# A change to a kernel

A Trainium2 kernel in raw Bass. Each change is traced through the code before it is run; then its result is given, and at the end why.

## The inputs

The reference program's inputs, by name, type and shape:

~~~text
L0_attn_x: float32 [16, 512, 128]
L0_attn_W_in: float32 [128, 512]
L0_attn_W_xp: float32 [256, 129]
L0_attn_W_B: float32 [64, 256]
L0_attn_W_C: float32 [64, 256]
L0_attn_W_out: float32 [256, 128]
L0_attn_D: float32 [256]
L0_attn_A_log: float32 []
L0_ffn_Wg: float32 [8, 128]
L0_ffn_ln_scale: float32 [8, 128]
L0_ffn_ln_bias: float32 [8, 128]
L0_ffn_W1: float32 [8, 128, 32]
L0_ffn_b1: float32 [8, 32]
L0_ffn_W2: float32 [8, 32, 128]
L0_ffn_b2: float32 [8, 128]
L1_attn_Wq: float32 [1024, 128]
L1_attn_Wk: float32 [1024, 128]
L1_attn_Wv: float32 [128, 128]
L1_attn_Wdl: float32 [192, 128]
L1_attn_Wdt: float32 [16, 128]
L1_attn_Wout: float32 [128, 128]
L1_attn_A_log: float32 [16]
L1_attn_dt_bias: float32 [16]
L1_attn_Lp: float32 [16, 12]
L1_attn_ln_g: float32 [128]
L1_attn_ln_b: float32 [128]
L1_ffn_wf: float32 [128, 128]
L1_ffn_uf: float32 [128, 128]
L1_ffn_bf: float32 [128]
L1_ffn_wi: float32 [128, 128]
L1_ffn_ui: float32 [128, 128]
L1_ffn_bi: float32 [128]
L1_ffn_wc: float32 [128, 128]
L1_ffn_uc: float32 [128, 128]
L1_ffn_bc: float32 [128]
L1_ffn_wo: float32 [128, 128]
L1_ffn_uo: float32 [128, 128]
L1_ffn_bo: float32 [128]
L1_ffn_in_c: float32 [128]
~~~

## The kernel

This version passes the check below. Parts that the changes do not touch are left out, as marked.

~~~python
import numpy as np
B, T, D = 16, 512, 128
TILES = T // 128
INNER, STATE = 256, 64
E, HID = 8, 32
H, HS, HD = 16, 64, 8
LEVELS = 10
CHUNK = 32
NODES = 32
EPS = 1e-5
BIG = 1e30
def _weight_columns():
# ... lines 13 to 26 left out
def _offsets(columns):
    at, out = 0, {}
# ... lines 29 to 32 left out
def build(nc, x, weights, consts, out):
# ... lines 34 to 38 left out
    wat, wwidth = _offsets(_weight_columns())
    cat, cwidth = _offsets(_const_columns())
    with ExitStack() as ctx:
        def sb(name, cols, dt=fp32, rows=128):
            return ctx.enter_context(nc.sbuf_tensor(name, [rows, cols], dt))
# ... lines 44 to 48 left out
        W = sb("W", kept)
        K = sb("K", cwidth)
        def w(name, a=0, b=None, rows=128):
            at, width = wat[name]
# ... lines 53 to 55 left out
        def k(name, a=0, b=None, rows=128):
            at, width = cat[name]
            return K[0:rows, at + a:at + (width if b is None else b)]
        def tile(t, n, width=128):
            return t[:, n * width:(n + 1) * width]
# ... lines 61 to 66 left out
        GT = sb("GT", H * 128)
# ... lines 68 to 97 left out
        x1 = sb("x1", T)
# ... lines 99 to 105 left out
        xn1 = sb("xn1", T)
# ... lines 107 to 109 left out
        lam = sb("lam", TILES * 160)
        x1Th = sb("x1Th", T, fp32r)
        x1Tl = sb("x1Tl", T, fp32r)
        cgt = sb("cgt", 64)
# ... lines 114 to 120 stand in the diff
        lam_own = sb("lam_own", 64 * 6)
        member = sb("member", NODES)
        left_t = sb("left_t", 128)
# ... lines 124 to 126 left out
        vp = sb("vp", 2048)
        vbd = sb("vbd", TILES * 512)
        rs = sb("rs", 2048)
        ms = sb("ms", 2048)
        nodes = ms
        yt, ytT, ob = rs[:, 0:T], rs[:, T:2 * T], skip
        tf, ti, tg = ms[:, 0:T], ms[:, T:2 * T], rs[:, 3 * T:4 * T]
# ... lines 134 to 136 left out
        cell = sb("cell", T)
        hx_dram = nc.dram_tensor("hx_scratch", (B, 128, T), fp32, kind="Internal").ap()
        res_dram = nc.dram_tensor("res_scratch", (B, 128, T), fp32, kind="Internal").ap()
        res = sb("res", T)
        WQ, WK = w("Wq"), w("Wk")
        POOL_ADDS = 9
        spare = sb("spare", 2 * T)
# ... lines 144 to 152 stand in the diff
        names = """ident_loaded front_loaded products_loaded consts_loaded heads_loaded loaded folded setup_ps setup_ev bias_ready G_ps G_ready Gh_ready Gl_ready gates_xh_ready gates_xl_ready
            x_loaded st0_ready mv0_ready ln0_steps r0_ready vr_steps q0_ready rr_ready xn_ready xh_ready
            xnT_ps xhT_ps xnT_ready xhT_ready logit_ps top1_steps ohT_ready delta_ps sp0_steps delta_ready decay0_ready
# ... lines 156 to 160 left out
            lev_diff lev_neg e4_ready alpha_steps beta_ready vp_ready r_ps r_copied m_ps m_copied
            gx_ps gx_copied cgrow_ready diff_ready diff_abs decay_ready own_steps lamx_ready nodes_ready nodesT_ready
            s_ps lam_ps dlam_ready w_ready vbd_zero vbd_ready y1_ps ym_ready y2_ps lev_ps lev_ready levsum_ready
            yt_ready ytT_ps ytT_ready wo_ps ob_ready st2_ready mv2_ready ln2_ready r2_ready n_ready
            res_init skip_ready ng_ready res_ready res_stored f_ps i_ps g_ps tf_ready ti_ready tg_ready ig_ready c_ready
            cp_ps cp_ready end_loaded0 end_loaded1 end_loaded2 end_sum end_tanh end_add end_pool_add end_stored""".split()
        R = {n: sem(n) for n in names}
        def later(i, n=0):
            return not (isinstance(i, int) and i == 0 and n == 0)
        def view(ap, spec, **sizes):
            return ap.rearrange(spec, **sizes)
        def spread(ap, shape):
            return ap.broadcast_to(shape)
# ... lines 174 to 183 left out
        def _(sp):
            def first():
                load_x(0)
                heads, rest, front = wat["Wq"][0], cat["sel6"][0], wat["Wvdw"][0]
                sp.dma_start(K[:, 0:rest], consts[:, 0:rest]).then_inc(R["ident_loaded"], 16)
                sp.dma_start(W[:, 0:front], weights[:, 0:front]).then_inc(R["front_loaded"], 16)
                sp.dma_start(gx[:, 0:heads - kept], weights[:, kept:heads]).then_inc(R["products_loaded"], 16)
                sp.dma_start(K[:, rest:cwidth], consts[:, rest:cwidth]).then_inc(R["consts_loaded"], 16)
                sp.dma_start(gx[:, heads - kept:wwidth - kept], weights[:, heads:wwidth]).then_inc(R["heads_loaded"], 16)
                sp.dma_start(W[:, front:kept], weights[:, front:kept]).then_inc(R["loaded"], 16)
            def load_x(j):
                if later(j):
                    sp.wait_ge(R["x1_ready"], j)
# ... lines 197 to 201 left out
            def store_hx(i):
                sp.wait_ge(R["vdw_ready"], 4 * i + 4)
                sp.dma_start(view(row(hx_dram, i), "p (k d) -> p k d", d=D),
                             view(vdw[:, :], "p (k c) -> p k c", k=TILES)[:, :, 304:432]).then_inc(R["hx_stored"], 16)
            def store_res(i):
                sp.wait_ge(R["res_ready"], i + 1)
                sp.dma_start(row(res_dram, i), res[:, :]).then_inc(R["res_stored"], 16)
            def load(group, hx, rs):
                for b in range(*hx):
                    sp.dma_start(end_hx[b], row(hx_dram, b)).then_inc(R[f"end_loaded{group}"], 16)
                for b in range(*rs):
                    sp.dma_start(end_res[b], row(res_dram, b)).then_inc(R[f"end_loaded{group}"], 16)
# ... lines 214 to 219 left out
            def store(b, end_view, src):
                sp.dma_start(view(out[b], "(k p) d -> p k d", p=128)[:, end_view], view(src, "p (k d) -> p k d", d=D)[:, end_view])\
                    .then_inc(R["end_stored"], 16)
            def last():
                sp.wait_ge(R["res_stored"], 16 * (B - 2))
                sp.wait_ge(R["hx_stored"], 16 * (B - 1))
# ... lines 226 to 236 stand in the diff
                    store(b, whole, end_hx[b])
                for b in range(POOL_ADDS, B - 1):
                    sp.wait_ge(R["end_add"], b + 1 - POOL_ADDS)
                    store(b, whole, end_hx[b])
                for half in range(2):
                    sp.wait_ge(R["end_add"], B - POOL_ADDS + 1 + half)
                    store(B - 1, slice(2 * half, 2 * half + 2), end_hx[B - 1])
                sp.wait_ge(R["end_stored"], 16 * (B + 1))
            schedule(sp, first, stages, last)
        @block.tensor
        def _(pe):
            def delta_weights():
                pe.wait_ge(R["front_loaded"], 16)
                pe.wait_ge(R["products_loaded"], 16)
                for q in range(2):
                    mm = pe.matmul(P1[1][:, 0:128], w("WinT", 128 * q, 128 * q + 128),
                                   spread(w("wdelta", q, q + 1), [128, 128]), start=(q == 0), stop=(q == 1))
# ... lines 254 to 274 left out
            def fold_heads(order, m):
                bank = (0, 1, 3, 4)[order % 4]
# ... lines 277 to 285 left out
                for a in range(4):
                    h = 4 * g + a
                    rows, cols = slice(HS * (h // 8), HS * (h // 8) + HS), slice(D * (h % 8), D * (h % 8) + D)
# ... lines 289 to 339 left out
            def logits(j):
# ... lines 341 to 345 left out
                pe.matmul(P0[2][0:32, :], w("WgT"), xnT[:, :], start=True, stop=True).then_inc(R["logit_ps"], 1)
            def deltas(j):
                pe.matmul(P0[0][:, :], Mdelta[:, :], xnT[:, :], start=True, stop=True).then_inc(R["delta_ps"], 1)
            def project(j, bank, free, value, lhs, done):
                pe.wait_ge(R[free], value)
                pe.matmul(P0[bank][:, :], lhs, xnT[:, :], start=True, stop=True).then_inc(R[done], 1)
# ... lines 352 to 398 left out
            def values(j):
                pe.wait_ge(R["x1T_ready"], j + 1)
                for n, free in enumerate(("dlam_ready", "ym_ready", "yt_ready", "x1Th_ready")):
                    if n == 0 and not later(j):
                        pe.wait_ge(R["G_ready"], 8)
                    if n == 3:
                        pe.wait_ge(R[free], j + 1)
                    elif later(j):
                        pe.wait_ge(R[free], 4 * j)
                    pe.matmul(P1[(2 + n) % 5][:, 0:VDW], tile(x1T, n), w("Wvdw"), start=True, stop=True)\
                        .then_inc(R["vdw_ps"], 1)
            def heads(i, a, b):
                for h in range(a, b):
                    if h < 4:
                        pe.wait_ge(R["vdw_ready"], 4 * i + h + 1)
                    else:
                        pe.wait_ge(R["gx_copied"], 16 * i + h - 2)
                    if h == 0:
                        pe.wait_ge(R["x1Tl_ready"], i + 1)
                    if not later(i) and h % 8 == 0:
                        pe.wait_ge(R["Gl_ready"], h // 8 + 1)
                    pe.matmul(head_bank(h)[:, :], tile(Gl, h), x1Th[:, :], start=True, stop=False)
                    pe.matmul(head_bank(h)[:, :], tile(Gh, h), x1Tl[:, :], start=False, stop=False)
                    pe.matmul(head_bank(h)[:, :], tile(Gh, h), x1Th[:, :], start=False, stop=True).then_inc(R["gx_ps"], 1)
            def running_sums(i):
# ... lines 424 to 426 left out
                for n in range(1, TILES):
                    mm = pe.matmul(P1[2][:, H * n:64], spread(ones[:, 0:1], [128, 128]), g[:, 0:64 - H * n],
                                   start=False, stop=(n == TILES - 1))
                mm.then_inc(R["cgT_ps"], 1)
            def left_ends(i):
# ... lines 432 to 434 left out
                pe.matmul(P1[2][:, 192:224], k("sel_last"),
                          view(cgt[:, :], "p (a b h) -> p a b h", a=2, b=2)[:, :, 0, :], start=True, stop=True)
                pe.matmul(P1[2][:, 224:240], k("sel_last"), cgt[:, 16:32], start=True, stop=True)\
# ... lines 438 to 456 stand in the diff
                    pe.wait_ge(R["G_ready"], 8)
                for g in range(4):
                    if g == 3:
                        pe.wait_ge(R["m_copied"], 4 * i + 1)
                    bank = P1[(4, 0, 3, 4)[g]]
                    for a in range(4):
                        h = 4 * g + a
                        mm = pe.matmul(bank[:, 120 * a:120 * a + 120], tile(GT, h),
                                       view(rs[:, 0:1920], "p (n c) -> p n c", c=128)[:, :, HD * h:HD * h + HD],
                                       start=True, stop=True)
                    mm.then_inc(R["m_ps"], 1)
            def pair_scores(i, n):
                if n == 0:
                    if later(i):
                        pe.wait_ge(R["ob_ready"], i)
                    pe.wait_ge(R["gx_copied"], 16 * i + 16)
                else:
                    pe.wait_ge(R["w_ready"], 4 * i + n)
                for c in range(4):
                    mm = pe.matmul(P1[1][32 * c:32 * c + 32, :], x1T[:, 128 * n + 32 * c:128 * n + 32 * c + 32],
                                   view(gx[:, :], "p (h t) -> p h t", h=H)[:, :, 128 * n + 32 * c:128 * n + 32 * c + 32],
                                   start=True, stop=True)
                mm.then_inc(R["s_ps"], 1)
# ... lines 480 to 486 left out
            def levels(i, n):
                pe.wait_ge(R["m_copied"], 4 * i + 4)
                if n > 0:
                    pe.wait_ge(R["lev_ready"], 4 * i + n)
                node = lambda a: tile(ms, a)
# ... lines 492 to 499 stand in the diff
            def chunk_values(i, n):
                if n > 0:
# ... lines 502 to 505 left out
                for g in range(4):
                    at = 512 * n + 128 * g
                    mm = pe.matmul(tile(P1[3], g), pair[:, at:at + 128], vbd[:, at:at + 128], start=True, stop=True)
# ... lines 509 to 529 left out
            def recurrence(i, j, n):
                if n == 0:
                    pe.wait_ge(*((R["c_ready"], i) if later(i) else (R["gates_xl_ready"], 1)))
                    if j is None:
                        pe.wait_ge(R["x1Tl_ready"], i + 1)
                free, done = ("g0_ready", "g1_ready", "x1_ready")[n], ("f_ps", "i_ps", "g_ps")[n]
                pe.wait_ge(R[free], B if j is None else j + 1)
                pe.matmul(P0[n][:, :], tile(gates_xl, n), x1Th[:, :], start=True, stop=False)
                pe.matmul(P0[n][:, :], tile(gates_xh, n), x1Tl[:, :], start=False, stop=False)
                pe.matmul(P0[n][:, :], tile(gates_xh, n), x1Th[:, :], start=False, stop=False)
                pe.matmul(P0[n][:, :], w("gates_c", 128 * n, 128 * n + 128), cell[:, :],
                          start=False, stop=True).then_inc(R[done], 1)
            def stages(i, j):
                if i is not None:
# ... lines 544 to 553 stand in the diff
                    logits(j)
                    deltas(j)
                if i is not None:
                    left_ends(i)
                    heads(i, 8, 12)
                if j is not None:
                    scan_x(j)
                if i is not None:
                    heads(i, 12, 14)
                if j is not None:
                    scan_b(j)
                if i is not None:
                    heads(i, 14, H)
# ... lines 567 to 607 left out
                if i is not None:
                    chunk_values(i, 3)
                    if j is not None:
                        recurrence(i, j, 0)
                        recurrence(i, j, 1)
                if j is not None:
                    turn_x1(j)
                if i is not None:
                    chunk_sums(i, 3)
                    if j is not None:
                        recurrence(i, j, 2)
# ... lines 619 to 623 left out
            def cell_out():
                pe.wait_ge(R["c_ready"], B)
                pe.wait_ge(R["tf_ready"], B)
                for n in range(TILES):
                    mm = pe.matmul(tile(P0[0], n), tile(cell, n), w("uo"), start=True, stop=True)
# ... lines 629 to 641 stand in the diff
                left_halves(i)
                pair_levels(i, 0)
                node_matrices(i)
# ... lines 645 to 658 left out
        def _(act):
# ... lines 660 to 665 left out
            def scan_weights():
                for n, dst in enumerate((MB, MC)):
                    act.wait_ge(R["setup_ps"], 4 + n)
                    act.activation(dst[:, :], P1[2 - n][:, 0:256], ACT.Copy).then_inc(R["setup_ev"], 1)
# ... lines 670 to 673 left out
            def heads_high_part():
                act.wait_ge(R["G_ready"], 4)
                for half in range(2):
                    act.activation(tile(Gh, half, 1024), tile(pair, half, 1024), ACT.Copy).then_inc(R["Gh_ready"], 1)
            def first():
# ... lines 679 to 686 left out
                act.activation(Mdelta[:, :], P1[1][:, 0:128], ACT.Copy).then_inc(R["setup_ev"], 1)
# ... lines 688 to 708 left out
                act.activation(gates_xh[:, :], w("gates_x"), ACT.Copy).then_inc(R["gates_xh_ready"], 1)
# ... lines 710 to 730 left out
            def turned_n(j):
# ... lines 732 to 734 left out
                act.activation(xnT[:, :], P0[0][:, :], ACT.Copy).then_inc(R["xnT_ready"], 1)
            def turned_h(j):
# ... lines 737 to 739 left out
                act.activation(xhT[:, :], P0[1][:, :], ACT.Copy).then_inc(R["xhT_ready"], 1)
            def delta(j):
# ... lines 742 to 744 left out
                act.activation(sp0[:, :], P0[0][:, :], ACT.Abs).then_inc(R["sp0_steps"], 1)
# ... lines 746 to 749 left out
            def decay(j):
                act.wait_ge(R["delta_ready"], j + 1)
                act.activation(decay0[:, :], decay0[:, :], ACT.Exp, scale=neg_a0[:, 0:1]).then_inc(R["decay0_ready"], 1)
            def xi_copy(j):
                if later(j):
                    act.wait_ge(R["yd1_ready"], j)
                for q, bank in ((0, 1), (1, 2)):
                    act.wait_ge(R[f"xi{q}_ps"], j + 1)
                    act.activation(tile(xi, q, T), P0[bank][:, :], ACT.Copy).then_inc(R[f"xi{q}_ready"], 1)
            def gate_tanh(j, q):
# ... lines 760 to 762 left out
                act.activation(tile(th, q, T), P0[1 + q][:, :], ACT.Tanh, scale=0.5).then_inc(R[f"th{q}_ready"], 1)
# ... lines 764 to 777 left out
            def turned1(i):
# ... lines 779 to 781 left out
                act.activation(x1T[:, :], P1[0][:, :], ACT.Copy).then_inc(R["x1T_ready"], 1)
            def high_part(i):
# ... lines 784 to 786 left out
                act.activation(x1Th[:, :], P1[0][:, :], ACT.Copy).then_inc(R["x1Th_ready"], 1)
            def values(i):
                if later(i):
                    act.wait_ge(R["vbd_ready"], i)
                if later(i):
                    act.wait_ge(R["vp_ready"], i)
# ... lines 793 to 798 left out
            def heads(i, a, b):
                for h in range(a, b):
                    if h == 0:
                        if later(i):
                            act.wait_ge(R["s_ps"], 4 * i)
                    act.wait_ge(R["gx_ps"], 16 * i + h + 1)
                    act.activation(tile(gx, h, T), head_bank(h)[:, :], ACT.Copy).then_inc(R["gx_copied"], 1)
# ... lines 806 to 812 left out
            def lam_logs(i):
                if later(i):
                    act.wait_ge(R["nodes_ready"], i)
                if later(i):
                    act.wait_ge(R["alpha_steps"], 2 * i)
                act.wait_ge(R["vdw_ready"], 4 * i + 4)
                act.activation(view(lam[:, :], "p (k c) -> p k c", k=TILES),
# ... lines 820 to 822 left out
                act.activation(lam[:, :], lam[:, :], ACT.Exp, scale=-1.0).then_inc(R["lam_steps"], 1)
                act.wait_ge(R["lam_steps"], 3 * i + 2)
                act.activation(lam[:, :], lam[:, :], ACT.Ln, bias=1.0).then_inc(R["lam_steps"], 1)
            def own_values(i):
# ... lines 827 to 830 left out
                for c in range(4):
                    p = slice(32 * c, 32 * c + 32)
                    cp = act.activation(view(vbd[p, :], "p (n g c v) -> p n g c v", n=TILES, g=4, c=4)[:, :, :, c],
                                        view(view(vdw[p, :], "p (n c) -> p n c", n=TILES)[:, :, 0:128],
                                             "p n (g v) -> p n g v", g=4), ACT.Copy)
# ... lines 836 to 841 stand in the diff
                    act.wait_ge(R["diff_ready"], 4 * i + n + 1)
                    act.activation(tile(pair, n, 512), tile(pair, n, 512), ACT.Abs).then_inc(R["diff_abs"], 1)
            def pair_decay(i):
# ... lines 845 to 847 left out
            def left_halves(i, a, b):
                if a == 0 and later(i):
                    act.wait_ge(R["m_ps"], 4 * i)
                    act.wait_ge(R["ob_ready"], i)
                    act.wait_ge(R["c_ready"], B if isinstance(i, int) else i)
# ... lines 853 to 859 stand in the diff
                for g in range(4):
                    act.wait_ge(R["m_ps"], 4 * i + g + 1)
                    src = view(P1[(4, 0, 3, 4)[g]][:, 0:480], "p (a n e) -> p a n e", a=4, e=HD)
                    dst = view(ms[:, 0:1920], "p (n g a e) -> p g a n e", g=4, a=4, e=HD)[:, g]
                    for a in range(4):
                        cp = act.activation(dst[:, a], src[:, a], ACT.Copy)
                    cp.then_inc(R["m_copied"], 1)
            def project_out(i):
                act.wait_ge(R["ytT_ps"], i + 1)
                act.activation(ytT[:, :], P1[1][:, :], ACT.Copy).then_inc(R["ytT_ready"], 1)
            def recurrence(i, n):
                ps, done = (("f_ps", "tf_ready"), ("i_ps", "ti_ready"), ("g_ps", "tg_ready"))[n]
                act.wait_ge(R[ps], i + 1)
                act.activation((tf, ti, tg)[n][:, :], P0[n][:, :], ACT.Tanh, bias=w("gate_b", n, n + 1),
# ... lines 874 to 880 stand in the diff
                if i is not None and j is not None:
                    rstd0(j)
                if i is not None:
                    heads(i, 0, 2)
                    gate_logs(i)
# ... lines 886 to 894 stand in the diff
                if j is not None:
                    delta(j)
                if i is not None:
                    heads(i, 8, 10)
                    level_decay(i)
                    heads(i, 10, 12)
                if j is not None:
# ... lines 902 to 913 stand in the diff
                    left_halves(i, 2, TILES)
                    own_values(i)
                    node_matrices(i)
# ... lines 917 to 923 left out
                if j is not None:
                    rstd(j, mv1[:, :], sm1, "mv1_ready", "ln1_ready", "r1_ready")
                    if i is not None:
                        gelus()
                        recurrence(i, 0)
                        recurrence(i, 1)
                    turned1(j)
                    high_part(j)
                    if i is not None:
                        recurrence(i, 2)
# ... lines 934 to 936 left out
            def last():
                i = B - 1
                values(i)
# ... lines 940 to 954 stand in the diff
                pair_decay(i)
                left_halves(i, 2, TILES)
                own_values(i)
                node_matrices(i)
                for b in range(B):
                    end_tanh(b)
# ... lines 961 to 965 left out
        def _(dve):
            steps = [0]
            def step(ins):
                steps[0] += 1
# ... lines 970 to 975 stand in the diff
                w1 = view(w("W1"), "p (e h) -> p e h", e=E)
                step(dve.tensor_tensor(w1, w1, spread(w("lns").unsqueeze(2), [128, E, HID]), ALU.mult))
                step(dve.tensor_scalar(w("Wout0"), w("Wout0"), 0.5, None, ALU.mult))
            def expert_sums():
                b2 = w("b2", rows=32)
                part, rest = th[0:32, 0:128], th[0:32, 128:256]
                step(dve.memset(th[0:32, 256:384], 0.0))
                for n in range(3):
                    step(dve.tensor_copy(b2_b[:, :], b2 if n == 0 else rest))
                    step(dve.tensor_copy(part, b2_b[:, :]))
                    if n < 2:
                        step(dve.tensor_tensor(rest, b2 if n == 0 else rest, part, ALU.subtract))
                    step(dve.scalar_tensor_tensor(th[0:32, 256:384], part, k("b2_part", n, n + 1, 32), th[0:32, 256:384],
                                                  ALU.mult, ALU.add))
                step(dve.tensor_copy(b2_b[:, :], th[0:32, 256:384]))
            def later_weights():
                step(dve.tensor_tensor_scan(upto[:, :], spread(ones[:, 0:1], [128, 128]), ident, 0.0, ALU.mult, ALU.add))
# ... lines 993 to 995 left out
                step(dve.tensor_scalar(w("gates_c"), w("gates_c"), 0.5, None, ALU.mult))
                step(dve.tensor_scalar(w("gate_b", 0, 2), w("gate_b", 0, 2), 0.5, None, ALU.mult))
                step(dve.tensor_scalar(cell[:, :], spread(w("c0"), [128, T]), 2.0, None, ALU.mult))
            def node_vectors():
# ... lines 1000 to 1002 left out
                at = 0
                for level in range(5, 0, -1):
                    count = CHUNK >> level
# ... lines 1006 to 1022 left out
            def heads_low_part(half):
                dve.wait_ge(R["Gh_ready"], half + 1)
# ... lines 1025 to 1082 left out
            def turn_logits(j):
                dve.wait_ge(R["logit_ps"], j + 1)
                dve.transpose(lgT[:, :], P0[2][0:32, :]).then_inc(R["top1_steps"], 1)
            def top1(j):
# ... lines 1087 to 1093 left out
                dve.tensor_tensor(eq, lg, spread(mx.unsqueeze(2), [32, 16, E]), ALU.is_ge).then_inc(R["top1_steps"], 1)
# ... lines 1095 to 1137 left out
            def gate0(j, q):
# ... lines 1139 to 1142 left out
                dve.scalar_tensor_tensor(tile(y, q, T), tile(xi, q, T), w("Dskip", q, q + 1), tile(y, q, T),
                                         ALU.mult, ALU.add).then_inc(R[f"yd{q}_ready"], 1)
# ... lines 1145 to 1148 left out
            def sum0(j):
# ... lines 1150 to 1152 left out
                dve.tensor_tensor(x1[:, :], P0[2][:, :], xin[:, :], ALU.add).then_inc(R["x1_ready"], 1)
            def norm1(i):
# ... lines 1155 to 1157 left out
                if later(i):
                    dve.wait_ge(R["skip_ready"], i)
                    dve.wait_ge(R["r_ps"], 4 * i)
                normalise(xn1, x1, mv1, sm1[:, 4:8]).then_inc(R["xn1_ready"], 1)
# ... lines 1162 to 1164 left out
            def gate_inputs(i):
                c = lambda n: dts[:, 64 * n:64 * n + 64]
                heads = lambda ap: view(ap, "p (k h) -> p k h", k=TILES)
# ... lines 1168 to 1170 left out
                dve.tensor_tensor(heads(c(0)), view(vdw[:, :], "p (k c) -> p k c", k=TILES)[:, :, 288:304],
                                  spread(w("dtb").unsqueeze(1), [128, TILES, H]), ALU.add).then_inc(R["dt_in"], 1)
            def gates1(i):
                c = lambda n: dts[:, 64 * n:64 * n + 64]
                heads = lambda ap: view(ap, "p (k h) -> p k h", k=TILES)
                dve.wait_ge(R["dt_act"], 3 * i + 2)
                dve.tensor_scalar(c(4), c(2), 1.0, 1.0, ALU.add, ALU.subtract).then_inc(R["dt_steps"], 1)
                dve.wait_ge(R["dt_act"], 3 * i + 3)
                dve.wait_ge(R["dt_steps"], 6 * i + 1)
                dve.scalar_tensor_tensor(c(5), c(4), 0.0, c(4), ALU.is_equal, ALU.add).then_inc(R["dt_steps"], 1)
# ... lines 1181 to 1188 left out
                dve.scalar_tensor_tensor(c(8), c(0), 0.0, c(7), ALU.max, ALU.add).then_inc(R["dt_steps"], 1)
# ... lines 1190 to 1192 left out
            def lam_sum(i):
                dve.wait_ge(R["lam_steps"], 3 * i + 3)
                l = view(lam[:, :], "p (k c) -> p k c", k=TILES)
                dve.scalar_tensor_tensor(l, view(vdw[:, :], "p (k c) -> p k c", k=TILES)[:, :, 128:288], 0.0, l,
                                         ALU.max, ALU.add).then_inc(R["lam_ready"], 1)
            def fold_own(i):
                dve.wait_ge(R["lam_ready"], i + 1)
                if later(i):
                    dve.wait_ge(R["nodes_ready"], i)
                l = view(lam[:, :], "p (m l) -> p m l", l=LEVELS)
                own = view(lam_own[:, :], "p (m l) -> p m l", l=6)
                dve.tensor_tensor(own, spread(l[:, :, 0:1], [128, 64, 6]),
                                  spread(own_coef[:, :].unsqueeze(1), [128, 64, 6]), ALU.mult).then_inc(R["own_steps"], 1)
                dve.tensor_tensor(l[:, :, 1:6], l[:, :, 1:6],
                                  spread(rbit[:, :].unsqueeze(1), [128, 64, 5]), ALU.mult).then_inc(R["own_steps"], 1)
                dve.wait_ge(R["own_steps"], 2 * i + 2)
                dve.tensor_tensor(l[:, :, 1:6], l[:, :, 1:6], own[:, :, 0:5], ALU.add).then_inc(R["lamx_ready"], 1)
            def node_lams(i):
# ... lines 1211 to 1216 left out
                at = 0
                for level in range(5, 0, -1):
                    count = CHUNK >> level
# ... lines 1220 to 1222 left out
                dve.tensor_copy(nd[:, :, at:at + 1], own[:, :, 5:6]).then_inc(R["nodes_ready"], 1)
            def node_rows(i):
                dve.wait_ge(R["nodes_ready"], i + 1)
# ... lines 1226 to 1233 left out
            def level_factors(i):
                dve.wait_ge(R["cgc_ps"], i + 1)
                P = P1[2]
                dve.tensor_tensor(view(lev[:, 0:128], "p (a m) -> p a m", a=2), view(P[:, 64:192], "p (a m) -> p a m", a=2),
                                  spread(cgt[:, :].unsqueeze(1), [128, 2, 64]), ALU.subtract)
                dve.tensor_tensor(view(lev[:, 128:192], "p (a b h) -> p a b h", a=2, b=2),
                                  spread(view(P[:, 192:224], "p (a h) -> p a h", a=2).unsqueeze(2), [128, 2, 2, H]),
                                  view(cgt[:, :], "p (a b h) -> p a b h", a=2, b=2), ALU.subtract)
                dve.tensor_tensor(view(lev[:, 192:256], "p (a h) -> p a h", a=TILES),
                                  spread(P[:, 224:240].unsqueeze(1), [128, TILES, H]),
# ... lines 1244 to 1247 left out
            def level_weights(i):
                dve.wait_ge(R["lam_ready"], i + 1)
                for n in range(TILES):
                    last = dve.tensor_tensor(view(alpha[:, :], "p (l k h) -> p l k h", l=4, k=TILES)[:, :, n],
                                             view(lam[:, :], "p (k h l) -> p k l h", k=TILES, l=LEVELS)[:, n, 6:10],
                                             spread(view(k("alpha_mask"), "p (l k) -> p l k", l=4)[:, :, n:n + 1], [128, 4, H]),
                                             ALU.mult)
                last.then_inc(R["alpha_steps"], 1)
# ... lines 1256 to 1270 stand in the diff
                    dve.wait_ge(R["y1_ps"], 4 * i)
                dve.transpose(view(pair[:, :], "p (m t) -> p m t", t=CHUNK), spread(cgt[:, :].unsqueeze(2), [128, 64, CHUNK]))\
                    .then_inc(R["cgrow_ready"], 1)
            def pair_weights(i, n):
                dve.wait_ge(R["decay_ready"], 4 * i + n + 1)
                dve.wait_ge(R["lam_ps"], 4 * i + n + 1)
                dve.tensor_tensor(tile(pair, n, 512), tile(pair, n, 512), P1[2][:, :], ALU.mult)\
                    .then_inc(R["dlam_ready"], 1)
                dve.wait_ge(R["s_ps"], 4 * i + n + 1)
                dve.wait_ge(R["dlam_ready"], 4 * i + n + 1)
                dve.tensor_tensor(tile(pair, n, 512), tile(pair, n, 512), P1[1][:, :], ALU.mult)\
                    .then_inc(R["w_ready"], 1)
            def level_sum(i, n):
                dve.wait_ge(R["lev_ps"], 4 * i + n + 1)
                al = view(alpha[:, :], "p (l k h) -> p k l h", l=4, k=TILES)[:, n]
                runs = [[(0, 0, 2)], [(0, 0, 3)], [(0, 0, 2), (2, 3, 1)], [(0, 0, 4)]][n]
                for at, level, count in runs:
                    o = view(lv[:, 128 * at:128 * (at + count)], "p (l h e) -> p l h e", l=count, e=HD)
# ... lines 1289 to 1293 left out
                count = sum(r[2] for r in runs)
# ... lines 1295 to 1304 left out
            def tile_sum(i, n):
# ... lines 1306 to 1310 left out
                dve.tensor_tensor(tile(yt, n), lvs[:, :], P1[4][:, 0:128], ALU.add).then_inc(R["yt_ready"], 1)
            def attention_out(i):
                dve.wait_ge(R["wo_ps"], i + 1)
                dve.wait_ge(R["skip_ready"], i + 1)
                dve.tensor_tensor(ob[:, :], P1[1][:, :], skip[:, :], ALU.add).then_inc(R["ob_ready"], 1)
# ... lines 1316 to 1321 left out
            def recurrence(i):
                dve.wait_ge(R["tf_ready"], i + 1)
                if later(i):
                    dve.wait_ge(R["c_ready"], i)
                dve.scalar_tensor_tensor(tf[:, :], tf[:, :], 1.0, cell[:, :], ALU.add, ALU.mult)
                dve.wait_ge(R["tg_ready"], i + 1)
                dve.wait_ge(R["ti_ready"], i + 1)
                dve.scalar_tensor_tensor(ti[:, :], ti[:, :], 1.0, tg[:, :], ALU.add, ALU.mult).then_inc(R["ig_ready"], 1)
                dve.wait_ge(R["ig_ready"], i + 1)
                dve.wait_ge(R["g_ps"], i + 1)
                dve.scalar_tensor_tensor(cell[:, :], tf[:, :], 0.5, ti[:, :], ALU.mult, ALU.add).then_inc(R["c_ready"], 1)
            def cell_out():
                dve.wait_ge(R["cp_ps"], 1)
                dve.tensor_tensor(view(c_out[:, :], "p (k d) -> p k d", d=D), view(P0[0][:, :], "p (k d) -> p k d", d=D),
# ... lines 1336 to 1348 stand in the diff
                if i is not None:
                    gate_inputs(i)
                if j is not None:
# ... lines 1352 to 1412 left out
            def last_attention_out():
                dve.wait_ge(R["wo_ps"], B)
                dve.wait_ge(R["res_ready"], B - 1)
                dve.tensor_tensor(ob[:, :], P1[1][:, :], xn1[:, :], ALU.add).then_inc(R["ob_ready"], 1)
            def last_norm():
# ... lines 1418 to 1424 left out
                dve.wait_ge(R["end_add"], B - POOL_ADDS)
                for n in range(TILES):
                    done = dve.scalar_tensor_tensor(tile(end_hx[B - 1], n), tile(skip, n), sm2[:, 4 + n:5 + n],
                                                    tile(end_hx[B - 1], n), ALU.mult, ALU.add)
                    if n % 2 == 1:
                        done.then_inc(R["end_add"], 1)
            def last():
# ... lines 1432 to 1442 left out
                recurrence(i)
# ... lines 1444 to 1447 left out
                pair_weights(i, 0)
                own_heads(i, 0)
                pair_weights(i, 1)
                level_sum(i, 0)
                tile_sum(i, 0)
                own_heads(i, 1)
                pair_weights(i, 2)
                level_sum(i, 1)
# ... lines 1456 to 1470 stand in the diff
                last_norm()
            schedule(dve, first, stages, last)
        @block.gpsimd
        def _(pool):
            def residual(j):
# ... lines 1476 to 1478 left out
                pool.tensor_tensor(view(res[:, :], "p (k d) -> p k d", d=D), view(x1[:, :], "p (k d) -> p k d", d=D),
                                   spread(w("lnbias").unsqueeze(1), [128, TILES, D]), ALU.add).then_inc(R["res_init"], 1)
            def pair_differences(i):
                pool.wait_ge(R["loaded"], 16)
                pool.wait_ge(R["cgrow_ready"], i + 1)
                for n in range(TILES):
                    pw = view(tile(pair, n, 512), "p (m t) -> p m t", t=CHUNK)
                    pool.tensor_tensor(pw, pw, spread(cgt[:, H * n:H * n + H].unsqueeze(2), [128, H, CHUNK]), ALU.subtract)\
                        .then_inc(R["diff_ready"], 1)
            def level_values(i):
                if later(i):
# ... lines 1490 to 1502 stand in the diff
            def keep_skip(i):
                pool.wait_ge(R["loaded"], 16)
                if later(i):
                    pool.wait_ge(R["ob_ready"], i)
                pool.tensor_copy(skip[:, :], xn1[:, :]).then_inc(R["skip_ready"], 1)
            def finish(i):
                pool.wait_ge(R["n_ready"], i + 1)
                pool.tensor_tensor(view(skip[:, :], "p (k d) -> p k d", d=D), view(skip[:, :], "p (k d) -> p k d", d=D),
                                   spread(w("lng").unsqueeze(1), [128, TILES, D]), ALU.mult).then_inc(R["ng_ready"], 1)
                pool.wait_ge(R["ng_ready"], i + 1)
                pool.tensor_tensor(res[:, :], res[:, :], skip[:, :], ALU.add).then_inc(R["res_ready"], 1)
            def last_residual():
                pool.wait_ge(R["x1_ready"], B)
                pool.wait_ge(R["xn1_ready"], B)
                pool.tensor_tensor(view(x1[:, :], "p (k d) -> p k d", d=D), view(x1[:, :], "p (k d) -> p k d", d=D),
                                   spread(w("lnbias").unsqueeze(1), [128, TILES, D]), ALU.add).then_inc(R["res_init"], 1)
            def end_sum(b):
                rows = lambda ap: view(ap, "p (k d) -> p k d", d=D)
                hx = view(vdw[:, :], "p (k c) -> p k c", k=TILES)[:, :, 304:432] if b == B - 1 else rows(end_hx[b])
                pool.tensor_tensor(rows(end_hx[b]), hx, rows(c_out[:, :]), ALU.add).then_inc(R["end_sum"], 1)
            def end_add(b):
                pool.wait_ge(R["end_tanh"], b + 1)
                pool.tensor_tensor(end_hx[b], end_hx[b], end_res[b], ALU.add).then_inc(R["end_pool_add"], 1)
            def last():
# ... lines 1527 to 1531 left out
                pool.wait_ge(R["nodes_ready"], B)
                pool.wait_ge(R["cp_ready"], 1)
# ... lines 1534 to 1540 stand in the diff
                    end_add(b)
            def stages(i, j):
                pair_differences(i)
# ... lines 1544 to 1553 left out
def _pack(columns, parts):
    at, width = _offsets(columns)
# ... lines 1556 to 1559 left out
def _consts():
# ... lines 1561 to 1566 left out
    at = 0
    for level in range(5, 0, -1):
# ... lines 1569 to 1581 left out
    beta = np.zeros((128, TILES, 5), np.float32)
# ... lines 1583 to 1603 left out
def kernel(**inputs):
# ... lines 1605 to 1610 left out
    heads = lambda v: _np.concatenate([_columns_of(v[:H * HS // 2], HS), _columns_of(v[H * HS // 2:], HS)], 0)
# ... lines 1612 to 1644 left out
~~~

## The check

Each version is built for the chip and then run in the instruction-level simulator with its race detector on. The run must end, and the outputs must be finite and agree with the reference within bounds. A version can fail by a data race, a semaphore race, a deadlock, NaN or inf, wrong values, a read of memory that it has not written, or a refusal by the build. The simulator fills memory that was never written with NaN and refuses most reads of bytes that still belong to an earlier tile.

## Change 1, to the kernel above

~~~diff
--- before.py
+++ after.py
@@ -114,7 +114,6 @@
         lev = sb("lev", 256)
         e4 = sb("e4", 256)
         alpha = sb("alpha", 256)
-        beta = sb("beta", TILES * 5 * H)
         gx = sb("gx", H * T)
         pair = sb("pair", TILES * 512)
         nodesT = sb("nodesT", TILES * 512)
@@ -144,9 +143,9 @@
         free = [tile(t, n, T) for t in (y, gelu, xi, th) for n in range(2)] \
             + [t[:, :] for t in (xnT, xhT, xn, xh, xin, decay0, MBC)] \
             + [w("Win"), W[:, wat["Wout0"][0]:wat["b2"][0]], tile(spare, 0, T), tile(spare, 1, T)]
-        end_hx = free[0:9] + [tile(GT, n, T) for n in range(4)] + [tile(vp, n, T) for n in range(2)] + [free[18]]
-        end_res = free[9:18] + [tile(vp, n, T) for n in range(2, 4)] + [tile(gx, n, T) for n in range(3)] \
-            + [res[:, :], x1[:, :]]
+        end_hx = free[0:9] + [tile(vp, n, T) for n in range(4)] \
+            + [cell[:, :], W[:, wat["gates_c"][0]:wat["gates_c"][0] + T], free[18]]
+        end_res = free[9:18] + [tile(GT, n, T) for n in range(4)] + [lam[:, 0:T], res[:, :], x1[:, :]]
         c_out = sp0
         P0 = [psum(f"p0_{n}") for n in range(3)]
         P1 = [psum(f"p1_{n}") for n in range(5)]
@@ -226,11 +225,14 @@
                 sp.wait_ge(R["x1_ready"], B)
                 sp.wait_ge(R["u1_ps"], B)
                 load(0, (0, 9), (0, 9))
+                sp.wait_ge(R["cp_ps"], 1)
+                load(1, (13, 15), (0, 0))
+                sp.wait_ge(R["r_ps"], 4 * B)
+                load(1, (9, 13), (0, 0))
+                sp.wait_ge(R["nodes_ready"], B)
+                load(2, (0, 0), (13, 14))
                 sp.wait_ge(R["m_ps"], 4 * B)
-                sp.wait_ge(R["r_ps"], 4 * B)
-                load(1, (9, 15), (9, 11))
-                sp.wait_ge(R["s_ps"], 4 * B)
-                load(2, (0, 0), (11, 14))
+                load(2, (0, 0), (9, 13))
                 whole = slice(0, TILES)
                 for b in range(POOL_ADDS):
                     sp.wait_ge(R["end_pool_add"], b + 1)
@@ -438,19 +440,24 @@
                     .then_inc(R["cgc_ps"], 1)
             def left_halves(i):
                 pe.wait_ge(R["vp_ready"], i + 1)
-                for n in range(TILES):
-                    if n < 3:
-                        pe.wait_ge(R["gx_copied"], 16 * i + 14 + n)
-                    else:
-                        pe.wait_ge(R["r_copied"], 4 * i + 1)
-                    bank = P1[(3, 4, 0, 3)[n]]
-                    if n == 1:
-                        pe.matmul(bank[:, 384:512], tile(xn1, 0), vp[:, 512:640], start=True, stop=False)
-                        pe.matmul(bank[:, 384:512], tile(xn1, 1), vp[:, 1024:1152], start=False, stop=True)
-                    at = (0, 640, 1152, 1664)[n]
-                    cols = 512 if n in (0, 2) else 384
-                    pe.matmul(bank[:, 0:cols], tile(xn1, n), vp[:, at:at + cols], start=True, stop=True)\
-                        .then_inc(R["r_ps"], 1)
+                low, high, at = slice(0, 64), slice(64, 128), (0, 512, 896, 1280)
+                pe.wait_ge(R["gx_copied"], 16 * i + 15)
+                for n in range(TILES):
+                    if n == 2:
+                        pe.wait_ge(R["gx_copied"], 16 * i + 16)
+                    low_mm = pe.matmul(P1[(3, 0)[n // 2]][:, 256 * (n % 2):256 * (n % 2) + 256], tile(xn1, n)[low, :],
+                                       vp[low, at[n]:at[n] + 256], start=True, stop=True)
+                    high_mm = pe.matmul(tile(P1[4], n), tile(xn1, n)[high, :], vp[high, at[n]:at[n] + 128],
+                                        start=True, stop=True)
+                    if n % 2 == 1:
+                        low_mm.then_inc(R["r_ps"], 1)
+                high_mm.then_inc(R["r_ps"], 1)
+                pe.wait_ge(R["r_copied"], 4 * i + 1)
+                for a, n in enumerate((0, 2)):
+                    pe.matmul(tile(P1[3], a), tile(xn1, n), vp[:, at[n] + 256:at[n] + 384], start=True, stop=True)
+                pe.matmul(tile(P1[3], 2), tile(xn1, 0), vp[:, 384:512], start=True, stop=False)
+                pe.matmul(tile(P1[3], 2), tile(xn1, 1), vp[:, at[1] + 256:at[1] + 384], start=False, stop=True)\
+                    .then_inc(R["r_ps"], 1)
             def node_matrices(i):
                 pe.wait_ge(R["r_copied"], 4 * i + 4)
                 if not later(i):
@@ -492,8 +499,8 @@
                 bank = P1[0]
                 for c in range(2):
                     pe.matmul(bank[64 * c:64 * c + 64, 0:128], x1T[:, 128 * n + 64 * c:128 * n + 64 * c + 64],
-                              node(4 * n + c), start=True, stop=True)
-                full = [4 * n + 2] + [[], [3], [7], [11, 7]][n]
+                              node((2 * n, 8 + n)[c]), start=True, stop=True)
+                full = [2 * n + 1] + [[], [12], [14], [13, 14]][n]
                 for a, m in enumerate(full):
                     mm = pe.matmul(bank[:, 128 * (a + 1):128 * (a + 2)], tile(x1T, n), node(m), start=True, stop=True)
                 mm.then_inc(R["lev_ps"], 1)
@@ -544,10 +551,12 @@
                     heads(i, 0, 4)
                 if j is not None:
                     turn_xn(j)
+                if i is not None:
+                    heads(i, 4, 5)
+                if j is not None:
                     turn_xh(j)
                 if i is not None:
-                    heads(i, 4, 6)
-                    heads(i, 6, 7)
+                    heads(i, 5, 7)
                     running_sums(i)
                     heads(i, 7, 8)
                 if j is not None:
@@ -629,13 +638,13 @@
                 mm.then_inc(R["cp_ps"], 1)
             def last():
                 i = B - 1
-                for n in range(3):
-                    recurrence(i, None, n)
-                heads(i, 0, 7)
+                heads(i, 0, 4)
+                recurrence(i, None, 0)
                 running_sums(i)
-                heads(i, 7, 8)
+                recurrence(i, None, 1)
                 left_ends(i)
-                heads(i, 8, 13)
+                recurrence(i, None, 2)
+                heads(i, 4, 13)
                 cell_out()
                 heads(i, 13, H)
                 pair_scores(i, 0)
@@ -836,6 +845,8 @@
                 cp.then_inc(R["vbd_ready"], 1)
             def level_decay(i):
                 act.wait_ge(R["lev_neg"], i + 1)
+                if later(i):
+                    act.wait_ge(R["vp_ready"], i)
                 act.activation(e4[:, :], lev[:, :], ACT.Exp).then_inc(R["e4_ready"], 1)
             def pair_distance(i):
                 for n in range(TILES):
@@ -853,7 +864,7 @@
                 for n in range(a, b):
                     cols = 384 if n == 3 else 512
                     act.wait_ge(R["r_ps"], 4 * i + n + 1)
-                    act.activation(rs[:, 512 * n:512 * n + cols], P1[(3, 4, 0, 3)[n]][:, 0:cols], ACT.Copy)\
+                    act.activation(rs[:, 512 * n:512 * n + cols], P1[(3, 0, 4, 3)[n]][:, 0:cols], ACT.Copy)\
                         .then_inc(R["r_copied"], 1)
             def node_matrices(i):
                 act.wait_ge(R["nodesT_ready"], i + 1)
@@ -874,7 +885,9 @@
                                scale=(0.5, 0.5, 1.0)[n]).then_inc(R[done], 1)
             def end_tanh(b):
                 act.wait_ge(R["end_sum"], b + 1)
-                act.activation(end_hx[b], end_hx[b], ACT.Tanh).then_inc(R["end_tanh"], 1)
+                if b >= POOL_ADDS + 3:
+                    act.wait_ge(R["end_add"], b - 2 - POOL_ADDS)
+                act.activation(end_hx[b] if b < POOL_ADDS else P0[b % 3][:, :], end_hx[b], ACT.Tanh).then_inc(R["end_tanh"], 1)
             def stages(i, j):
                 if i is not None:
                     values(i)
@@ -886,9 +899,12 @@
                     heads(i, 2, 4)
                 if j is not None:
                     turned_n(j)
+                if i is not None:
+                    heads(i, 4, 5)
+                if j is not None:
                     turned_h(j)
                 if i is not None:
-                    heads(i, 4, 6)
+                    heads(i, 5, 6)
                     lam_logs(i)
                 if i is not None:
                     heads(i, 6, 8)
@@ -902,12 +918,12 @@
                     xi_copy(j)
                 if i is not None:
                     heads(i, 12, 14)
+                if j is not None:
+                    decay(j)
+                if i is not None:
+                    heads(i, 14, H)
                     if later(i):
                         rstd2(i - 1)
-                if j is not None:
-                    decay(j)
-                if i is not None:
-                    heads(i, 14, H)
                     pair_distance(i)
                     left_halves(i, 0, 2)
                     pair_decay(i)
@@ -940,15 +956,15 @@
                 gate_logs(i)
                 lam_logs(i)
                 rstd2(i - 1)
-                heads(i, 0, 3)
+                heads(i, 0, 4)
                 exps()
                 recurrence(i, 0)
-                heads(i, 3, 6)
                 recurrence(i, 1)
+                heads(i, 4, 6)
+                recurrence(i, 2)
                 heads(i, 6, 8)
-                recurrence(i, 2)
+                level_decay(i)
                 heads(i, 8, 11)
-                level_decay(i)
                 heads(i, 11, H)
                 pair_distance(i)
                 left_halves(i, 0, 2)
@@ -970,6 +986,8 @@
                 ins.then_inc(R["folded"], 1)
                 dve.wait_ge(R["folded"], steps[0])
             def expert_weights():
+                half = k("beta_mask", 0, 1)
+                step(dve.tensor_tensor(half, half, k("beta_mask", 1, 2), ALU.add))
                 step(dve.tensor_copy(expert_b[:, :], k("expert", rows=32)))
                 dve.wait_ge(R["setup_ps"], 2)
                 dve.tensor_tensor(bias_u[:, :], P1[0][:, 0:2], w("b1"), ALU.add).then_inc(R["bias_ready"], 1)
@@ -1256,15 +1274,8 @@
                 dve.wait_ge(R["e4_ready"], i + 1)
                 dve.wait_ge(R["alpha_steps"], 2 * i + 1)
                 dve.tensor_tensor(alpha[:, :], alpha[:, :], e4[:, :], ALU.mult).then_inc(R["alpha_steps"], 1)
-                bt = view(beta[:, :], "p (k s h) -> p k s h", k=TILES, s=5)
-                bm = view(k("beta_mask"), "p (k s) -> p k s", k=TILES)
-                e = view(e4[:, :], "p (l k h) -> p k l h", l=4, k=TILES)
-                if later(i):
-                    dve.wait_ge(R["vp_ready"], i)
-                dve.tensor_tensor(bt[:, :, 0:2], spread(e[:, :, 0:1], [128, TILES, 2, H]),
-                                  spread(bm[:, :, 0:2].unsqueeze(3), [128, TILES, 2, H]), ALU.mult)
-                dve.tensor_tensor(bt[:, :, 2:5], e[:, :, 1:4],
-                                  spread(bm[:, :, 2:5].unsqueeze(3), [128, TILES, 3, H]), ALU.mult).then_inc(R["beta_ready"], 1)
+                dve.wait_ge(R["alpha_steps"], 2 * i + 2)
+                dve.tensor_scalar(e4[:, 0:64], e4[:, 0:64], k("beta_mask", 0, 1), None, ALU.mult).then_inc(R["beta_ready"], 1)
             def token_rows(i):
                 dve.wait_ge(R["cgt_ready"], i + 1)
                 if later(i):
@@ -1336,13 +1347,13 @@
                                   spread(w("bo").unsqueeze(1), [128, TILES, D]), ALU.add).then_inc(R["cp_ready"], 1)
             def end_add(b):
                 dve.wait_ge(R["end_tanh"], b + 1)
-                if b == 11:
-                    dve.wait_ge(R["end_loaded2"], 16 * 3)
+                if b == POOL_ADDS:
+                    dve.wait_ge(R["end_loaded2"], 16 * 5)
                 if b == B - 2:
                     dve.wait_ge(R["res_ready"], B - 1)
                 if b == B - 1:
                     dve.wait_ge(R["res_init"], B)
-                dve.tensor_tensor(end_hx[b], end_hx[b], end_res[b], ALU.add).then_inc(R["end_add"], 1)
+                dve.tensor_tensor(end_hx[b], P0[b % 3][:, :], end_res[b], ALU.add).then_inc(R["end_add"], 1)
             def stages(i, j):
                 if j is not None:
                     norm0(j)
@@ -1456,15 +1467,17 @@
                 tile_sum(i, 1)
                 end_add(POOL_ADDS)
                 own_heads(i, 2)
+                pair_weights(i, 3)
                 level_sum(i, 2)
-                pair_weights(i, 3)
                 tile_sum(i, 2)
                 end_add(POOL_ADDS + 1)
                 level_sum(i, 3)
+                end_add(POOL_ADDS + 2)
+                end_add(POOL_ADDS + 3)
                 own_heads(i, 3)
-                end_add(POOL_ADDS + 2)
+                end_add(POOL_ADDS + 4)
                 tile_sum(i, 3)
-                for b in range(POOL_ADDS + 3, B):
+                for b in range(POOL_ADDS + 5, B):
                     end_add(b)
                 last_attention_out()
                 stats2(i)
@@ -1490,13 +1503,13 @@
                     pool.wait_ge(R["r_ps"], 4 * i)
                 pool.wait_ge(R["beta_ready"], i + 1)
                 at = 0
-                for n, runs in enumerate((((0, 5),), ((0, 3), (4, 1)), ((0, 4),), ((0, 3),))):
+                for n, runs in enumerate((((0, 4),), ((0, 2), (3, 1)), ((0, 3),), ((0, 2),))):
                     v = view(vdw[:, VDW * n:VDW * n + 128], "p (h e) -> p h e", e=HD)
-                    bt = view(beta[:, 80 * n:80 * n + 80], "p (s h) -> p s h", h=H)
-                    for slot, count in runs:
+                    e = view(e4[:, :], "p (l k h) -> p k l h", l=4, k=TILES)[:, n]
+                    for level, count in runs:
                         last = pool.tensor_tensor(view(vp[:, at:at + 128 * count], "p (s h e) -> p s h e", s=count, e=HD),
                                                   spread(v.unsqueeze(1), [128, count, H, HD]),
-                                                  spread(bt[:, slot:slot + count].unsqueeze(3), [128, count, H, HD]),
+                                                  spread(e[:, level:level + count].unsqueeze(3), [128, count, H, HD]),
                                                   ALU.mult)
                         at += 128 * count
                 last.then_inc(R["vp_ready"], 1)
@@ -1534,7 +1547,7 @@
                 pool.wait_ge(R["end_loaded0"], 16 * 18)
                 for b in range(9):
                     end_sum(b)
-                pool.wait_ge(R["end_loaded1"], 16 * 8)
+                pool.wait_ge(R["end_loaded1"], 16 * 6)
                 for b in range(9, B):
                     end_sum(b)
                 for b in range(POOL_ADDS):
~~~

### Trace

1. Hunks in order.
   - `beta` buffer removed.
   - `end_hx`/`end_res` remapped: `vp`, `cell`, a `gates_c` span of `W`, `GT`, `lam`.
   - SP loads split over `end_loaded1` and `end_loaded2`.
   - PE `left_halves` rebuilt with K=64 halves into P1[3], P1[0], P1[4].
   - `levels` node indices changed.
   - PE `stages` moves head 4; PE `last` reorders heads, recurrences, `running_sums` and `left_ends`.
   - ACT: `level_decay` waits `vp_ready`; left-half copy banks become (3,0,4,3); `end_tanh` writes P0; `stages` and `last` reordered.
   - DVE: mask columns summed; `e4` masked in place; `end_add` reads P0; `last` reordered.
   - Pool: `level_values` reads `e4`; the end wait becomes 16*6.

2. Is `vp` packed as PE reads it? Pool counts 4, 2+1, 3 and 2 slots, giving starts 0, 512, 896, 1280 and an end at 1536. PE has `at = (0, 512, 896, 1280)`. Tile 1 holds levels 0, 1, 3, so `at[1]+256` = 768 is its level 3. Tile 2's level 2 is at 1152. These agree.

3. Are the nodes numbered alike? P1[3] first holds nodes 0-3 (tiles 0 and 1, level 0 low and level 1), P1[0] nodes 4-7, P1[4] nodes 8-11 (level 0 high), and P1[3] again nodes 12, 13, 14 (tile 0 level 2, tile 2 level 2, level 3). `levels` uses 2n, 8+n and 2n+1. It adds 12 for n=1, 14 for n=2 and 13, 14 for n=3. With the runs in `level_sum` these match.

4. Do the half-array matmuls collide? Low uses rows 0-63 and writes P1[3] or P1[0]; high uses rows 64-127 and writes P1[4]. The Trainium skill's PSUM page forbids different row tiles in one bank at once; these are different banks. The later full-K writes to P1[3] wait `r_copied >= 4i+1`. The `r_ps` increments come at low n=1, low n=3, high n=3 and the final group: four, as before. The tensor-engine page says matmuls complete in program order.

5. Does `e4` race? DVE waits `alpha_steps` 2i+2 before masking `e4[:, 0:64]`, which is exactly level 0. Pool waits `beta_ready`. ACT's next write waits `vp_ready >= i`. Closed. The mask sum is `beta_mask` columns 0+1; the constants are left out, but the low/high split is consistent with two disjoint half masks.

6. End loads: `end_loaded1` gets 2+4 = 6 DMAs and Pool waits 96. `end_loaded2` gets 1+4 = 5 and DVE waits 80 at b=9. `vp` is overwritten after `r_ps` 4B and `GT` after `m_ps` 4B. `cell` is overwritten after `cp_ps`, past PE's last read, and PE had waited `c_ready` B. `gates_c` is 384 columns, so 128 more columns of `W` are taken; their names are left out.

7. P0 rotation in the end: b=9, 10, 11 write banks 0, 1, 2. From b=12, ACT waits `end_add` b-11, so b=12 needs 1, which is b=9's add. The same bank is free. P0[0]'s `c_out` read precedes Pool's `cp_ready` wait. The P0[1] and P0[2] recurrence reads precede that wait too, since DVE waits for `ti_ready` and `tg_ready` before `cell_out`, and ACT's tanh waits for Pool's `end_sum`. The `end_add` counts in DVE `last` run 9, 10, 11, 12, 13, 14, 15, each once.

8. Which banks do the heads use? PE `values` fills `P1[(2 + n) % 5]`, that is 2, 3, 4, 0. Head h<4 waits `vdw_ready` 4i+h+1, so head 0 takes the bank freed by n=0: bank 2. Head 4 waits `gx_copied` 16i+2 (head 1 copied, bank 3), head 5 waits 3 (bank 4), head 6 waits 4 (bank 0). Banks 3, 4, 0 then rotate; heads 13, 14, 15 hold 3, 4, 0. This agrees with the 14, 15, 16 waits of the old `left_halves`. New `left_halves` waits 15 for banks 3 and 4, and 16 before bank 0: safe.

9. `running_sums` writes P1[2], the bank of head 0. Who orders it after ACT's read `tile(gx, 0)` from bank 2? In the old `last`, `heads(i, 0, 7)` came first and head 4's `gx_copied >= 242` (i=15) proved head 0 copied (241). In `stages`, heads up to 6 still precede it, so steady trips stay ordered.

10. New `last`: `heads(i, 0, 4)`, `recurrence(i, None, 0)`, `running_sums(i)`. Heads 0-3 wait only for `vdw_ready` 61 to 64. Head 0 adds `x1Tl_ready` 16. Recurrence 0 waits `c_ready` 15, `x1Tl_ready` 16 and `g0_ready` 16. None says that ACT copied head 0 of i=15; the wait for 242 now stands after `left_ends`.

11. Could the wait for `g` imply it? ACT `last` runs `values`, `gate_logs`, `lam_logs`, `rstd2`, then `heads(i, 0, 4)`. The softplus inputs of `g` (`dt_act` up to 48) come from `gate_logs`, ahead of head 0's copy. DVE `gates1` waits only `dt_act` and its own steps in the printed lines. So `g` can be ready with head 0's copy outstanding.

12. Could lines 424 to 426 wait for `gx_copied`? The loop uses `g`, and it accumulates with `start=False`, so the hidden lines must define `g` and issue the starting matmul. A wait for `g` makes three. That leaves no apparent room for another wait, though the text is left out.

13. Deadlock in the new order? ACT's recurrences 0 and 1 need `f_ps` and `i_ps`, which PE gives before head 4. ACT heads 4 and 5 need PE past recurrence 2, which needs no later ACT head. PE head 9 waits `gx_copied` 247 (head 6), copied after ACT's recurrence 2. `left_ends` waits for `cgt`, whose place in DVE `last` is left out. No cycle is shown.

14. The forecast: data layout, bank splits, counts and end buffers close. The weak place is `running_sums` in `last`, which would write P1[2] while ACT may still read head 0 there: unordered accesses to one bank from two engines. The Trainium skill's PSUM page calls such overlap a collision. The remaining doubt lies in three hidden lines. A data race is the likeliest first failure.

Verdict before the run: it fails with a data race (chance of passing: 30 in 100).

### Result

The version failed with a data race.

~~~text
PsumBankConflict: PSUM bank conflict (core 0): PE WRITE(p1_2) and the earlier Activation READ(p1_2) both use PSUM bank 5, partitions 0-31, and nothing orders them: the earlier instruction is Activation instruction #1326 and engine PE is only synchronized with Activation instructions through #1320.
Prior Instruction I-1806 : ACT Activation wait:S[gx_ps]>=241 out=[dt.float32@gx_set:[[8192, 128], [1, 512]]] in=[dt.float32@p1_2_set:[[512, 128], [1, 512]], 0, 1, 0] func=ActivationFunctionType.Copy  update:S[gx_copied]++1
Current Instruction I-1046 :  PE Matmult wait:S[g_ready]>=16 out=[dt.float32@p1_2_set:[[512, 128], [1, 64]]] in=[dt.float32@pair_set+576:[[2048, 128], [1, 64]], dt.float32@upto_set:[[128, 128], [1, 128]]] start_tensor_calc=True stop_tensor_calc=False tile_size=(128, 128) tile_position=(0, 0) 
~~~

## Trying a fix

Steps 9 and 10 found it: the PE write of p1_2 after g_ready>=16 is `running_sums` in `last`, and Activation #1326, the gx_ps>=241 copy, is head 0's. PE needs gx_copied 241 first; a wait in `last` keeps the new order.

~~~diff
--- before.py
+++ after.py
@@ -641,4 +641,5 @@
                 heads(i, 0, 4)
                 recurrence(i, None, 0)
+                pe.wait_ge(R["gx_copied"], 16 * i + 1)
                 running_sums(i)
                 recurrence(i, None, 1)
~~~

The count 241 is reached only when head 0's copy has completed, so every later PE write to P1[2] follows that read. ACT issues this copy before its own recurrences and needs only PE's head 0, already issued, so no cycle is visible. `left_ends` now stands before recurrence 2; a left-out DVE order there, or a fault in the rebuilt end buffers, could still show. Chance of passing: 83 in 100.

The patched version passed the check.

The run confirms that the wait for 241 cures the fault in the simulator; the patched version was not run on a chip. It gives up the overlap of `running_sums` and what follows on PE with that copy, and keeps the new order. The forecast's "needs only PE's head 0" is too narrow: ACT also waits `act.wait_ge(R["s_ps"], 4 * i)` there, behind earlier calls, some of whose waits are left out. The cycle it feared in left-out DVE lines did not appear.

## Why change 1 failed

The deciding rule is that two engines' accesses to one PSUM bank in the same 32-partition quadrant must be ordered, by the check and by the Trainium skill's PSUM page. Before the change, head 4's wait `16 * i + h - 2` stood ahead of `running_sums` in `last` and covered head 0's copy. By that page a chip can be harmed too: overlap raises `PSUM_COLLISION` and corrupts reads, and an early matmul would replace head 0's values in the columns it writes.

The trace in hindsight. The forecast was right, by the right cause. Steps 9 to 11 decided it, and they hold.

Steps 8 and 12 rested on left-out lines, `head_bank` and the opening of `running_sums`; the message confirmed that head 0 is in P1[2] and that PE had no wait covering its copy. It does not show the banks of the other heads. Step 6 left the names of 128 columns of `W` open, and step 5 the mask constants. The patched version, which adds one wait, passes with these and with step 13's order, so the check found no fault in them. No second fault showed.

To carry over. When a matmul that reuses a PSUM bank is moved ahead of other matmuls on PE, check whether a wait in the ones it passes was what proved that another engine's last access to that bank had finished, separately in the steady loop and in the hand-written last iteration.
